# A change to a kernel

A Trainium2 kernel in raw Bass for eight cores. Each change is traced through the code before it is run; then its result is given, and at the end why.

## The inputs

From the reference program:

~~~python
kernel_name = 'mk_seq_preln_d1_jaxref_r8_61cbba'
_drawn_inputs = setup_inputs
def setup_inputs(seed: int=0):
    np.random.seed(seed)
    _w = jnp.asarray
    def _L0_attn_setup():
        import jax, jax.numpy as jnp
        import numpy as np
        B, S, D = (4, 256, 128)
        H, K = (16, 64)
        EPS = 0.001
        key = jax.random.key(seed)
        ks = jax.random.split(key, 11)
        s = 0.02
        return {'x': jax.random.normal(ks[0], (B, S, D), jnp.float32), 'Wq': jax.random.normal(ks[1], (D, H, K), jnp.float32) * s, 'bq': jnp.zeros((H, K), jnp.float32), 'Wk': jax.random.normal(ks[2], (D, H, K), jnp.float32) * s, 'bk': jnp.zeros((H, K), jnp.float32), 'Wv': jax.random.normal(ks[3], (D, H, K), jnp.float32) * s, 'bv': jnp.zeros((H, K), jnp.float32), 'Wo': jax.random.normal(ks[4], (H, K, D), jnp.float32) * s, 'bo': jnp.zeros((D,), jnp.float32), 'gamma': jnp.ones((D,), jnp.float32), 'beta': jnp.zeros((D,), jnp.float32)}
    _L0_attn_in = _L0_attn_setup()
    def _L0_ffn_setup():
        import jax, jax.numpy as jnp
        import numpy as np
        B, S, D = (4, 256, 128)
        EXP = 4
        H = EXP * D
        E = 8
        TOP_K = 2
        key = jax.random.key(seed)
        ks = jax.random.split(key, 8)
        scale1 = 1.0 / np.sqrt(D)
        scale2 = 1.0 / np.sqrt(H)
        x = jax.random.normal(ks[0], (B, S, D), dtype=jnp.float32)
        W1 = jax.random.uniform(ks[1], (E, D, H), jnp.float32, -scale1, scale1)
        b1 = jax.random.uniform(ks[2], (E, H), jnp.float32, -scale1, scale1)
        W2 = jax.random.uniform(ks[3], (E, H, D), jnp.float32, -scale2, scale2)
        b2 = jax.random.uniform(ks[4], (E, D), jnp.float32, -scale2, scale2)
        Wr = jax.random.uniform(ks[5], (D, E), jnp.float32, -scale1, scale1)
        br = jax.random.uniform(ks[6], (E,), jnp.float32, -scale1, scale1)
        return {'input_emb': x, 'W1': W1, 'b1': b1, 'W2': W2, 'b2': b2, 'Wr': Wr, 'br': br}
    _L0_ffn_in = _L0_ffn_setup()
    _d = {'L0_attn_x': _L0_attn_in['x'], 'L0_attn_Wq': _L0_attn_in['Wq'], 'L0_attn_bq': _L0_attn_in['bq'], 'L0_attn_Wk': _L0_attn_in['Wk'], 'L0_attn_bk': _L0_attn_in['bk'], 'L0_attn_Wv': _L0_attn_in['Wv'], 'L0_attn_bv': _L0_attn_in['bv'], 'L0_attn_Wo': _L0_attn_in['Wo'], 'L0_attn_bo': _L0_attn_in['bo'], 'L0_attn_gamma': _L0_attn_in['gamma'], 'L0_attn_beta': _L0_attn_in['beta'], 'L0_ffn_W1': _L0_ffn_in['W1'], 'L0_ffn_b1': _L0_ffn_in['b1'], 'L0_ffn_W2': _L0_ffn_in['W2'], 'L0_ffn_b2': _L0_ffn_in['b2'], 'L0_ffn_Wr': _L0_ffn_in['Wr'], 'L0_ffn_br': _L0_ffn_in['br']}
    _x0 = _d['L0_attn_x']
    _d['L0_attn_x'] = jax.random.normal(jax.random.fold_in(jax.random.key(seed), 1), (4, 1024, 128), dtype=_x0.dtype)
    del _x0
    return _d
def setup_inputs(seed=0):
    import zlib
    import numpy as np
    out = dict(_drawn_inputs(seed))
    spreads = {'L0_attn_bq': (0.0, 0.8),
     'L0_attn_bk': (0.0, 0.8),
     'L0_attn_bv': (0.0, 0.1),
     'L0_attn_bo': (0.0, 0.1),
     'L0_attn_gamma': (1.0, 0.2),
     'L0_attn_beta': (0.0, 0.1)}
    factors = {'L0_attn_Wq': 8.0,
     'L0_attn_Wk': 8.0,
     'L0_attn_Wv': 8.0,
     'L0_ffn_b1': 7.641,
     'L0_ffn_b2': 6.454}
    for name, (base, spread) in spreads.items():
        noise = np.random.default_rng([zlib.crc32(name.encode()), seed]).standard_normal(out[name].shape)
        drawn = base * np.exp(spread * noise) if base else spread * noise
        out[name] = jnp.asarray(drawn.astype(out[name].dtype))
    for name, factor in factors.items():
        out[name] = (out[name] * factor).astype(out[name].dtype)
    return out
~~~

## The kernel

This version passes the check below. Parts that the changes do not touch are left out, as marked.

~~~python
from contextlib import ExitStack
import numpy as np
import concourse.bass as bass
from concourse import mybir
ALU = mybir.AluOpType
ACT = mybir.ActivationFunctionType
AX = mybir.AxisListType
F32 = mybir.dt.float32
F16 = mybir.dt.float16
BF16 = mybir.dt.bfloat16
P = 128
CORES = 8
HEADS, HEAD = 16, 64
HK = HEADS * HEAD
EXPERTS, HIDDEN = 8, 512
PAIRS = HEADS // 2
KEYS, QUERIES = 1024, 512
KT, QT = KEYS // P, QUERIES // P
HALF = QUERIES // 2
HT = HALF // P
FC = HIDDEN // P
UNITS = EXPERTS * FC
ATTN_EPS, LN_EPS = 1e-3, 1e-5
SCALE = HEAD ** -0.5
HEADROOM = 8.0
# ... lines 26 to 28 left out
COLS = DUP0 + 4
G0, BETA0, BO0, BR0 = 0, P, 2 * P, 3 * P
ROWS = BR0 + EXPERTS
WF = 2 * P
SLOTS_STAGE = 4
LATE = 9
STEPS = 8
TOTAL = PAIRS * STEPS
LAG = 3
RING = 4
STACKS = 3
SPLIT = PAIRS - 2
def step_parts(g):
    p, s = divmod(g, STEPS)
    if p < SPLIT:
        return p, s // 4, range(2 * (s % 4), 2 * (s % 4) + 2), 0, QUERIES
    half, r = divmod(g - SPLIT * STEPS, STEPS)
    return SPLIT + r // 4, r // 2 % 2, range(4 * (r % 2), 4 * (r % 2) + 4), half * HALF, HALF
def closes(g):
    return step_parts(g)[2][-1] == KT - 1
CLOSING = [g for g in range(TOTAL) if closes(g)]
CLOSED = {(step_parts(g)[0], step_parts(g)[3] // HALF): n + 1 for n, g in enumerate(CLOSING)}
CLOSE_BANK = [6] * (2 * SPLIT) + [6, 5] * 3 + [6, 4]
FIRST_USE = {}
# ... lines 53 to 56 left out
FIRST = [(0, "k0"), (0, "q"), (0, "k1"), (1, "k0"), (1, "k1"), (1, "q"), (0, "v0")]
FIRST_BANK = [2, 3, 6, 7, 2, 3, 6]
BY_BANK6 = (0, "v1")
BY_POOL = FIRST[2:]
# ... lines 61 to 71 left out
CTX_BEHIND, LAST_USE = ("ctx", PAIRS - 1, 0), ("ctx", PAIRS - 1, 1)
PROJ = list(FIRST)
USES = [("proj",) + FIRST[3], ("rows", 0, 0)]
# ... lines 75 to 82 left out
PROJ_AT = {what: i for i, what in enumerate(PROJ)}
LOW_AT = {what: i for i, what in enumerate(what for what in PROJ if what not in BY_POOL)}
ROWS_AT = {what[1:]: i for i, what in enumerate(u for u in USES if u[0] == "rows")}
CTX_AT = {what[1:]: i for i, what in enumerate(u for u in USES if u[0] == "ctx")}
FIRST_MAX, NATURAL_MAX = 8, 6
NATURAL = set(range(NATURAL_MAX)) | set(range(8, 12))
MAX_DONE = [8, 8, 9, 10, 12, 14, 15, 16]
MAX_FASTER = 44
def max_tiles(g):
    def done(i):
        if i < 0:
            return FIRST_MAX
        return MAX_DONE[i] if i < STEPS else min(i + 9 + max(0, min(i - MAX_FASTER, 4)), 8 * PAIRS)
    return range(done(g - 1), done(g))
UNIT, UNIT_BEFORE = {}, {}
_last = {}
def _take(use, unit):
    UNIT[use], UNIT_BEFORE[use] = unit, _last.get(unit)
    _last[unit] = use
# ... lines 102 to 107 left out
def scores_first(g):
    return g == 1
def close_first(g):
    return g >= TOTAL - 4
def low_by_vector(g):
    return (STEPS <= g < MAX_FASTER and g % 4 == 3) or g in (53, 55, 56, 58, 60, 61, 63)
def lows_done(g, by_vector):
    return sum(1 for i in range(g + 1) if low_by_vector(i) == by_vector)
LOADS_BEHIND_ROWS = {STEPS - 2: (1, 2), 2 * STEPS - 3: (3, 4), 3 * STEPS - 3: (5, 6), 4 * STEPS - 3: (7, 8)}
LATE_STEP = {min(4 + 6 * i, 50): i for i in range(LATE)}
WARM = 20
WARM_BETWEEN = 3, 2
HLAG = 6
HBUF = 8
SLOTS = 2 * UNITS
LOGITS, LOGITS_SHIFTED, LOGITS_EXP, ROUTING = (2, 29), (3, 30), (4, 32), (6, 34)
ROUTING_REST, ROUTING_T, B2_TERM = (8, 35), (14, UNITS + 14), (16, UNITS + 16)
CONTEXT_LEFT, PAIR_BEFORE_LAST = {2: TOTAL - 2, 3: TOTAL - 1}, 4
LAST_CTX, LAST_OUT, NORM_B, RESIDUAL_B, NORMALISE_B, X2_B = 5, 8, 11, 17, 22, 25
X2_BANK = (3, 7)
HIGH_A, LOW_B, HIGH_C = 0, 32, 64
STACK_ROWS = HIGH_C + EXPERTS
ROUTING_STACK = HLAG + FC, 36
def hidden_low_by_vector(u):
    return u % 4 == 3
def hidden_lows(u, by_vector):
    return sum(1 for i in range(u + 1) if hidden_low_by_vector(i) == by_vector)
def build_program():
    nc = bass.Bass("TRN2", target_bir_lowering=False)
    dram = {}
    for name, shape in (("x", [P, KT, P]), ("w_first", [P, 3, WF]), ("w_rest", [P, 3, HK - WF]),
                        ("cols", [P, COLS]), ("rows", [1, ROWS]), ("wr", [P, EXPERTS]),
                        ("b2", [EXPERTS, P]), ("late", [LATE, P, HK])):
        dram[name] = nc.dram_tensor(name, shape, F32, kind="ExternalInput").ap()
    out = nc.dram_tensor("out", [P, QT, P], F32, kind="ExternalOutput").ap()
    stack = ExitStack()
    with stack:
        def sb(name, shape, dt):
            return stack.enter_context(nc.sbuf_tensor(name, shape, dt))
        def sem(name):
            return stack.enter_context(nc.semaphore(name))
        psum = stack.enter_context(nc.psum_tensor("psum", [P, 8, 512], F32))
        ident, ident16 = sb("ident", [P, P], F32), sb("ident16", [P, P], F16)
        xb = sb("xb", [P, KT, P], F32)
        xn = sb("xn", [P, KT, P], F32)
        xT_hi, xT_lo = sb("xT_hi", [P, KEYS], F16), sb("xT_lo", [P, KEYS], F16)
        cols = sb("cols_sb", [P, COLS], F32)
        rows = sb("rows_sb", [P, ROWS], F32)
        wr_sb, b2_sb = sb("wr_sb", [P, EXPERTS], F32), sb("b2_sb", [STACK_ROWS, P], F32)
        b2_stack = sb("b2_stack", [STACK_ROWS, P], F16)
        neg_half = sb("neg_half", [P, KT], F32)
        stage = sb("stage", [P, SLOTS_STAGE, HK], F32)
        w_hi, w_lo = sb("w_hi", [P, 3, HK], F16), sb("w_lo", [P, 3, HK], F16)
        late_hi, late_lo = sb("late_hi", [P, LATE, HK], F16), sb("late_lo", [P, LATE, HK], F16)
        st, mv = sb("st", [P, KT, 6], F32), sb("mv", [P, KT, 2], F32)
        var_eps, rstd = sb("var_eps", [P, KT], F32), sb("rstd", [P, KT], F32)
        q_nat, k_nat = sb("q_nat", [P, 2, 2, QUERIES], F16), sb("k_nat", [P, 2, 2, KEYS], F16)
        q_both = sb("q_both", [P, STACKS, 2, 2, QUERIES], F16)
        q_stack, q_max = q_both[:, :, :, 0, :], q_both[:, :, :, 1, :]
        k_stack = sb("k_stack", [P, STACKS, 2, KEYS], F16)
        k_one = sb("k_one", [P, STACKS, 2, KEYS], F16)
        v_ext = sb("v_ext", [P, 2, KT, 2, V1 + 1], F16)
        mcol, mrow = sb("mcol", [P, 2, 2, QT], F32), sb("mrow", [QT, 2, 2, P], F16)
        probs, probs_lo = sb("probs", [P, RING, 2 * 512], F32), sb("probs_lo", [P, RING, 2 * 512], F16)
        rden = sb("rden", [P, 2, QT], F32)
        ctx = sb("ctx", [P, 2, QT, P], F32)
        cT_hi, cT_lo = sb("cT_hi", [P, PAIRS, QUERIES], F16), sb("cT_lo", [P, PAIRS, QUERIES], F16)
        y = sb("y", [P, QT, P], F32)
        st2, mv2 = sb("st2", [P, QT, 6], F32), sb("mv2", [P, 2, QT, 2], F32)
        var_eps2, rstd2 = sb("var_eps2", [P, 2, QT], F32), sb("rstd2", [P, 2, QT], F32)
        x2 = sb("x2", [P, QT, P], F32)
        x2T = sb("x2T", [P, QUERIES], F32)
        x2_hi, x2_lo = sb("x2_hi", [P, QUERIES], F16), sb("x2_lo", [P, QUERIES], F16)
        lg, lg2, ex, rest, wsel, rt = (sb(n, [P, QT, EXPERTS], F32)
                                       for n in ("lg", "lg2", "ex", "rest", "wsel", "rt"))
        top, rs = sb("top", [P, QT, 8], F32), sb("rs", [P, 2, QT], F32)
        rt_stack, rT = sb("rt_stack", [P, QT, STACK_ROWS], F16), sb("rT", [STACK_ROWS, QUERIES], F16)
        h32, h_lo = sb("h32", [P, HBUF, HALF], F32), sb("h_lo", [P, HBUF, HALF], F16)
        def high_half(ap):
            return ap.bitcast(BF16).rearrange("p (n two) -> p n two", two=2)[:, :, 1]
        s_x = [sem(f"x_loaded{i}") for i in range(2)]
        s_w0, s_w0r = sem("pair0_kq_weights_loaded"), sem("other_first_weights_loaded")
        s_table = sem("act_table_used")
        s_w1 = [sem(f"rest_of_{n}_weights_loaded") for n in "kqv"]
        s_cols, s_small = sem("bias_cols_loaded"), sem("small_loaded")
        s_late = [sem(f"late_loaded{i}") for i in range(SLOTS_STAGE)]
        s_ident16, s_b2_clear, s_b2_high, s_b2_low = (sem(n) for n in ("ident16_ready", "b2_cleared", "b2_hi_ready",
                                                                       "b2_lo_ready"))
        s_stack_clear, s_rt_high, s_rt_stack = (sem(n) for n in ("routing_stack_cleared", "routing_hi_ready",
                                                                 "routing_stack_ready"))
        s_ident0, s_ident, s_half = sem("ident_cleared"), sem("ident_ready"), sem("neg_half_ready")
        s_ones, s_one = sem("ones_rows_ready"), sem("ones_columns_ready")
        s_var, s_rstd = sem("ln1_variance"), sem("ln1_rstd")
        s_xn = sem("ln1_tile_done")
        s_xT, s_xTh, s_xTl = sem("xT_in_psum"), sem("xT_hi_ready"), sem("xT_lo_ready")
        s_w0h, s_w0l = sem("w0_hi_ready"), sem("w0_lo_ready")
        s_wh, s_whp, s_wl = sem("w_hi_ready"), sem("w_hi_by_gpsimd"), sem("w_lo_ready")
        s_lwh, s_lwl = sem("late_hi_ready"), sem("late_lo_ready")
        s_bo, s_beta = sem("bo_added"), sem("beta_added")
        s_pj, s_phi, s_plo = sem("projected"), sem("projection_hi"), sem("projection_lo")
        s_c32, s_plp = sem("projection_float32"), sem("projection_lo_by_gpsimd")
        s_kq = [sem(f"stacks_placed{b}") for b in range(STACKS)]
        s_lo1 = [sem(f"second_stacks_placed{b}") for b in range(STACKS)]
# ... lines 211 to 229 left out
        def low_done(what):
            if what in BY_POOL:
                return s_plp, BY_POOL.index(what) + 1
            return s_plo, LOW_AT[what] + 1
        def projection_read(what):
            if what == (0, "k1"):
                return s_c32, 1
            return (s_phi, PROJ_AT[what] + 1) if what in BY_POOL else low_done(what)
        def unit_free(use):
            before = UNIT_BEFORE[use]
            return (s_exp, before[1] + 1) if before[0] == "scores" else (s_red, before[1] + 1)
        def unit_banks(use):
            return psum[:, 2 * UNIT[use]:2 * UNIT[use] + 2, :]
        def chunk32(k):
            return probs[:, 1 + k % 6 // 2, k % 2 * 512:(k % 2 + 1) * 512]
        def bank7_free(use):
            before = USES[USES.index(use) - 1]
            if before[0] == "proj":
                return projection_read(before[1:])
            if before[0] == "rows":
                return s_mr, ROWS_AT[before[1:]] + 1
            return s_ctl, CTX_AT[before[1:]] + 1
        def placed_before(pair):
            return pair // STACKS + 1
        def stacks_placed(pair):
            return s_kq[pair % STACKS], 16 * 8 * placed_before(pair)
        def second_stacks_placed(pair):
            return s_lo1[pair % STACKS], 16 * 2 * placed_before(pair)
        def proj_bank(i):
            if PROJ[i] == BY_BANK6:
                return 6
            return FIRST_BANK[i] if i < len(FIRST) else 7
        WHICH = {"k": 0, "q": 1, "v": 2}
        def ctx_queries(pair, half):
            return slice(0, QUERIES) if pair < SPLIT else slice(HALF * half, HALF * (half + 1))
        FIRST_PART = [(slice(0, 2), slice(P, WF)), (2, slice(0, WF))]
        def pair_bias(pair, piece):
            c = (BQ0 if piece[0] == "q" else BK0) + pair
            return cols[:, c:c + 1]
        def sync_program(sp):
            for i in range(2):
                sp.dma_start(xb[:, QT * i:QT * (i + 1), :], dram["x"][:, QT * i:QT * (i + 1), :]).then_inc(s_x[i], 16)
            sp.dma_start(stage[:, 0:2, 0:P], dram["w_first"][:, 0:2, 0:P]).then_inc(s_w0, 16)
            sp.dma_start(cols[:], dram["cols"]).then_inc(s_cols, 16)
            sp.dma_start(stage[:, 0:2, P:WF], dram["w_first"][:, 0:2, P:WF]).then_inc(s_w0r, 16)
            sp.dma_start(stage[:, 2, 0:WF], dram["w_first"][:, 2, :]).then_inc(s_w0r, 16)
            for n in range(3):
                sp.dma_start(stage[:, n, WF:HK], dram["w_rest"][:, n, :]).then_inc(s_w1[n], 16)
            def load_late(i):
                sp.dma_start(stage[:, (3 + i) % SLOTS_STAGE, :], dram["late"][i]).then_inc(s_late[(3 + i) % SLOTS_STAGE], 16)
# ... lines 280 to 285 left out
            def place_k_high(pair):
                b = pair % STACKS
                sp.wait_ge(s_phi, PROJ_AT[pair, "k1"] + 1)
                for h in range(2):
                    r = slice(h * HEAD, (h + 1) * HEAD)
                    sp.dma_start(k_stack[0:HEAD, b, h, :], k_nat[r, pair % 2, 0, :]).then_inc(s_kq[b], 16)
                    sp.dma_start(k_stack[HEAD:P, b, h, :], k_nat[r, pair % 2, 0, :]).then_inc(s_kq[b], 16)
            def place_k_low(pair):
                b = pair % STACKS
                if pair == 0:
                    sp.wait_ge(*low_done((0, "k0")))
                sp.wait_ge(*low_done((pair, "k1")))
                for h in range(2):
                    sp.dma_start(k_one[0:HEAD, b, h, :],
                                 k_nat[h * HEAD:(h + 1) * HEAD, pair % 2, 1, :]).then_inc(s_lo1[b], 16)
            def place_q_high(pair):
                b = pair % STACKS
                sp.wait_ge(s_phi, PROJ_AT[pair, "q"] + 1)
                for h in range(2):
                    high = q_nat[h * HEAD:(h + 1) * HEAD, pair % 2, 0, :].unsqueeze(1).to_broadcast([HEAD, 2, QUERIES])
                    sp.dma_start(q_both[0:HEAD, b, h, :, :], high).then_inc(s_kq[b], 16)
            def place_q_low(pair):
                b = pair % STACKS
                sp.wait_ge(*low_done((pair, "q")))
                for h in range(2):
                    sp.dma_start(q_stack[HEAD:P, b, h, :],
                                 q_nat[h * HEAD:(h + 1) * HEAD, pair % 2, 1, :]).then_inc(s_kq[b], 16)
# ... lines 313 to 320 left out
            for g in range(TOTAL):
# ... lines 322 to 331 left out
                if g in LOADS_BEHIND_ROWS:
                    sp.wait_ge(s_row[0], 16 * (use[1] + 1))
                    for i in LOADS_BEHIND_ROWS[g]:
                        if i < SLOTS_STAGE:
                            sp.wait_ge(s_wl, i + 2)
                        else:
                            sp.wait_ge(s_lwl, i - SLOTS_STAGE + 1)
                        load_late(i)
            for a in range(2):
                sp.wait_ge(s_cb, EXPERTS * (a + 1))
                sp.dma_start(out[:, HT * a:HT * (a + 1), :], xb[:, HT * a:HT * (a + 1), :]).then_inc(s_out[a], 16)
            for a in range(2):
                sp.wait_ge(s_out[a], 16)
        def project(pe, what):
# ... lines 346 to 358 left out
            else:
                c = slice(512, 1024) if piece[:2] == "k1" else slice(0, 512)
                pe.matmul(psum[:, bank, :], wh, xT_hi[:, c], start=True, stop=False)
                if what == (0, "k0"):
                    pe.wait_ge(s_w0l, 1)
                pe.matmul(psum[:, bank, :], wl, xT_hi[:, c], start=False, stop=False)
                if what in ((0, "k0"), (0, "k1")):
                    pe.wait_ge(s_xTl, 1 + int(piece[1]))
                ins = pe.matmul(psum[:, bank, :], wh, xT_lo[:, c], start=False, stop=True)
            ins.then_inc(s_pj, 1)
        def tensor_program(pe):
            pe.wait_ge(s_ident, 1)
            def keep_warm(n):
                for i in range(n):
                    pe.matmul(psum[:, 5, 0:P], ident[:], ident[:], start=True, stop=True)
            keep_warm(WARM)
            for i in range(2):
                for t in range(QT):
                    pe.wait_ge(s_xn, QT * i + t + 1)
                    ins = pe.transpose(psum[:, i, t * P:(t + 1) * P], xn[:, QT * i + t, :], ident[:])
                ins.then_inc(s_xT, 1)
                keep_warm(WARM_BETWEEN[i])
            def max_tile(m):
                pair, h, t = m // 8, m // 4 % 2, m % 4
                b = pair % STACKS
                if m in NATURAL:
                    pe.wait_ge(s_phi, PROJ_AT[pair, "k1" if pair == 0 else "q"] + 1)
                    r = slice(h * HEAD, (h + 1) * HEAD)
                    q, k = q_nat[r, pair, 0, :], k_nat[r, pair, 0, :]
                else:
                    pe.wait_ge(*stacks_placed(pair))
# ... lines 390 to 396 left out
            def rows_of_max(pair, h):
                pe.wait_ge(s_red, 8 * pair + 4 * h + 4)
                pe.wait_ge(*bank7_free(("rows", pair, h)))
                pe.transpose(psum[0:QT, 7, 0:P], mcol[:, pair % 2, h, :], ident[:]).then_inc(s_mt, 1)
            def transpose_ctx(pair, half, use):
                pe.wait_ge(s_ctx, CLOSED[pair, half])
                pe.wait_ge(*bank7_free(use))
                for t in range(QT) if pair < SPLIT else range(HT * half, HT * (half + 1)):
                    ins = pe.transpose(psum[:, 7, t * P:(t + 1) * P], ctx[:, pair % 2, t, :], ident[:])
                ins.then_inc(s_ct, 1)
# ... lines 407 to 430 left out
            def third_unit_free(pe):
                pe.wait_ge(s_red, 8 * PAIRS)
                pe.wait_ge(s_exp, 1 + max(g for g in range(TOTAL) if UNIT["scores", g] == 2))
# ... lines 434 to 486 left out
            def transpose_x2(a):
                pe.wait_ge(s_x2, a + 1)
                if a == 0:
                    pe.wait_ge(s_exp, TOTAL)
                else:
                    pe.wait_ge(s_ctl, len(CTX_AT))
                for t in range(HT):
                    ins = pe.transpose(psum[:, X2_BANK[a], t * P:(t + 1) * P], x2[:, HT * a + t, :], ident[:])
                ins.then_inc(s_x2t, 1)
            def first_projection(i):
                if i == 0:
                    pe.wait_ge(s_xTh, 1)
                if i == 2:
                    pe.wait_ge(s_xTh, 2)
                if FIRST[i] in ((1, "k0"), (0, "v0")):
                    pe.wait_ge(s_wl, 1 if FIRST[i][0] == 1 else 2)
                if FIRST_BANK[i] in FIRST_BANK[:i]:
                    before = max(j for j in range(i) if FIRST_BANK[j] == FIRST_BANK[i])
                    pe.wait_ge(*projection_read(FIRST[before]))
                project(pe, FIRST[i])
            for i in range(3):
                first_projection(i)
            max_tile(0)
            max_tile(1)
            first_projection(3)
            first_projection(4)
            max_tile(2)
            first_projection(5)
# ... lines 515 to 520 left out
            for g in range(TOTAL + 1):
# ... lines 522 to 524 left out
                if use and use[0] == "proj":
                    if use[1] == 2 and use[2] in ("k0", "q", "v0"):
                        pe.wait_ge(s_wl, 3 + WHICH[use[2][0]])
                    if use[1:] == BY_BANK6:
                        pe.wait_ge(*projection_read((0, "v0")))
# ... lines 530 to 563 left out
            def transpose_routing(a):
                pe.wait_ge(s_rt_stack, a + 1)
                pe.wait_ge(s_ident16, 1)
                for t in range(HT):
                    ins = pe.transpose(psum[0:STACK_ROWS, 6, t * P // 2:(t + 1) * P // 2].bitcast(F16),
                                       rt_stack[:, HT * a + t, :], ident16[:])
                ins.then_inc(s_rtt, 1)
            def b2_term(a):
                pe.wait_ge(s_rts, a + 1)
                pe.wait_ge(s_b2_low, 1)
                for t in range(HT):
                    ins = pe.matmul(psum[:, 6, t * P:(t + 1) * P], rT[:, (HT * a + t) * P:(HT * a + t + 1) * P],
                                    b2_stack[:], start=True, stop=True)
                ins.then_inc(s_b2, 1)
# ... lines 578 to 637 left out
                    transpose_routing(u // UNITS)
                if u in B2_TERM:
                    b2_term(u // UNITS)
                if u >= HLAG:
                    second_product(u - HLAG)
        def scalar_program(act):
            act.wait_ge(s_half, 1)
            nc.scalar.activation(rt[:, 0, :], neg_half[:], ACT.Copy).then_inc(s_table, 1)
            def first_weights_high(part):
                n, c = FIRST_PART[part]
                act.wait_ge(s_w0r, 32)
                nc.scalar.activation(w_hi[:, n, c], stage[:, n, c], ACT.Copy).then_inc(s_wh, 1)
            def x_high(i):
                act.wait_ge(s_xT, i + 1)
                nc.scalar.activation(xT_hi[:, i * 512:(i + 1) * 512], psum[:, i, :], ACT.Copy).then_inc(s_xTh, 1)
            def projection_high(what):
                i = PROJ_AT[what]
                pair, piece = what
                act.wait_ge(s_pj, i + 1)
                src = psum[:, proj_bank(i), :]
                bias = None
                if piece[0] != "v":
                    bias = pair_bias(pair, piece)
                if what == (0, "k1"):
                    nc.scalar.activation(k_nat[:, 0, 0, 512:1024], src, ACT.Identity, bias=bias).then_inc(s_phi, 1)
                    nc.scalar.activation(chunk32(0), src, ACT.Identity, bias=bias).then_inc(s_c32, 1)
                    return
                if what in BY_POOL:
                    k = BY_POOL.index(what)
                    if bias is None:
                        nc.scalar.activation(chunk32(k), src, ACT.Copy).then_inc(s_c32, 1)
                    else:
                        nc.scalar.activation(chunk32(k), src, ACT.Identity, bias=bias).then_inc(s_c32, 1)
                if piece[0] == "v":
                    c = int(piece[1])
                    if pair >= 2:
                        last = max(g for g in range(TOTAL) if step_parts(g)[0] == pair - 2)
                        act.wait_ge(s_pv, last + 1)
                    nc.scalar.activation(v_ext[:, pair % 2, 4 * c:4 * c + 4, :, 0:HEAD],
                                         src.rearrange("p (t h k) -> p t h k", t=4, h=2), ACT.Copy).then_inc(s_phi, 1)
                    return
                if pair >= 2:
                    act.wait_ge(*stacks_placed(pair - 2))
                if (pair, piece) == (2, "k0"):
                    act.wait_ge(s_mx, NATURAL_MAX)
                if (pair, piece) == (3, "k0"):
                    act.wait_ge(s_mx, 12)
                if piece == "q":
                    nc.scalar.activation(q_nat[:, pair % 2, 0, :], src, ACT.Identity, bias=bias).then_inc(s_phi, 1)
                else:
                    c = int(piece[1])
                    nc.scalar.activation(k_nat[:, pair % 2, 0, c * 512:(c + 1) * 512], src, ACT.Identity,
                                         bias=bias).then_inc(s_phi, 1)
            def rows_of_max(pair, h):
                i = ROWS_AT[pair, h]
                act.wait_ge(s_mt, i + 1)
                if pair >= 2:
                    act.wait_ge(s_row[h], 16 * (pair - 1))
                nc.scalar.activation(mrow[:, pair % 2, h, :], psum[0:QT, 7, 0:P], ACT.Copy,
                                     bias=HEADROOM / SCALE, scale=-1.0).then_inc(s_mr, 1)
                act.wait_ge(s_mr, i + 1)
                act.dma_start(q_max[HEAD:HEAD + 1, pair % STACKS, h, :], mrow[:, pair % 2, h, :]).then_inc(s_row[h], 16)
            def ctx_high(pair, half):
                q = ctx_queries(pair, half)
                act.wait_ge(s_ct, CTX_AT[pair, half] + 1)
                nc.scalar.activation(cT_hi[:, pair, q], psum[:, 7, q], ACT.Identity,
                                     bias=cols[:, BV0 + pair:BV0 + pair + 1]).then_inc(s_cth, 1)
            act.wait_ge(s_w0, 16)
            nc.scalar.activation(w_hi[:, 0:2, 0:P], stage[:, 0:2, 0:P], ACT.Copy).then_inc(s_w0h, 1)
            x_high(0)
            first_weights_high(0)
            x_high(1)
            first_weights_high(1)
            act.wait_ge(s_cols, 16)
            for i in range(6):
                projection_high(FIRST[i])
            rows_of_max(0, 0)
            projection_high(FIRST[6])
            def read_bank7(use):
                if use and use[0] == "proj":
                    projection_high(use[1:])
                elif use and use[0] == "rows":
                    rows_of_max(use[1], use[2])
                elif use and use[0] == "ctx":
                    ctx_high(use[1], use[2])
            for g in range(TOTAL):
                use = through_bank7(g)
                if not scores_first(g) and use != CTX_BEHIND:
                    read_bank7(use)
                act.wait_ge(s_S, g + 1)
                if g >= RING:
                    act.wait_ge(s_pv, g - RING + 1)
                elif g > 0:
                    act.wait_ge(s_plp, min(2 * g, len(BY_POOL)))
                nc.scalar.activation(probs[:, g % RING, :],
                                     unit_banks(("scores", g)).rearrange("p a b -> p (a b)"),
                                     ACT.Exp, scale=SCALE).then_inc(s_exp, 1)
                if scores_first(g) or use == CTX_BEHIND:
                    read_bank7(use)
                if g in LATE_STEP:
                    i = LATE_STEP[g]
                    act.wait_ge(s_late[(3 + i) % SLOTS_STAGE], 16 * (i // SLOTS_STAGE + 1))
                    nc.scalar.activation(late_hi[:, i, :], stage[:, (3 + i) % SLOTS_STAGE, :], ACT.Copy).then_inc(s_lwh, 1)
            def x2_high(a):
                act.wait_ge(s_x2t, a + 1)
                q = slice(a * HALF, (a + 1) * HALF)
                nc.scalar.activation(x2_hi[:, q], psum[:, X2_BANK[a], 0:HALF], ACT.Copy).then_inc(s_x2h, 1)
            def x2_full(a):
                q = slice(a * HALF, (a + 1) * HALF)
                act.wait_ge(s_x2l, a + 1)
                nc.scalar.activation(x2T[:, q], psum[:, X2_BANK[a], 0:HALF], ACT.Copy).then_inc(s_x2f, 1)
            def logits_exp(a):
                act.wait_ge(s_lgr, a + 1)
                tt = slice(HT * a, HT * (a + 1))
                nc.scalar.activation(ex[:, tt, :], lg2[:, tt, :], ACT.Exp).then_inc(s_le, 1)
            def routing_copy(a):
                act.wait_ge(s_rtt, a + 1)
                nc.scalar.activation(rT[:, a * HALF:(a + 1) * HALF], psum[0:STACK_ROWS, 6, 0:HALF // 2].bitcast(F16),
                                     ACT.Copy).then_inc(s_rts, 1)
# ... lines 757 to 759 left out
            for u in range(SLOTS):
                act.wait_ge(s_h, u + 1)
                if u >= HBUF:
                    act.wait_ge(s_w2, u - HBUF + 1)
                s = u % UNITS
                nc.scalar.activation(h32[:, u % HBUF, :], psum[:, u % 3, 0:HALF], ACT.Relu,
                                     bias=cols[:, B10 + s:B10 + s + 1]).then_inc(s_h32, 1)
                if u == LOGITS_EXP[0]:
                    logits_exp(0)
# ... lines 769 to 777 left out
        def gpsimd_program(pool):
            nc.gpsimd.memset(ident[:], 0.0).then_inc(s_ident0, 1)
            nc.gpsimd.memset(neg_half[:], -0.5).then_inc(s_half, 1)
            pool.wait_ge(s_ident0, 1)
            nc.gpsimd.affine_select(out=ident[:], in_=ident[:], compare_op=ALU.not_equal, fill=1.0, base=0,
                                    pattern=[[-1, P]], channel_multiplier=1).then_inc(s_ident, 1)
            pool.wait_ge(s_half, 1)
            pool.wait_ge(s_ident, 1)
            two_ones = float(np.array([1, 1], np.float16).view(np.float32)[0])
            for b in range(STACKS):
                nc.gpsimd.memset(k_one[HEAD:HEAD + 1, b, :, :].rearrange("p h k -> p (h k)").bitcast(F32),
                                 two_ones).then_inc(s_ones, 1)
            pool.wait_ge(s_ones, STACKS)
            def first_root(i):
                pool.wait_ge(s_var, i + 1)
                tt = slice(QT * i, QT * (i + 1))
                nc.gpsimd.tensor_tensor(rstd[:, tt], var_eps[:, tt], neg_half[:, tt], ALU.pow).then_inc(s_rstd, 1)
            def weights_high(n):
                pool.wait_ge(s_w1[n], 16)
                nc.gpsimd.tensor_copy(w_hi[:, n, WF:HK], stage[:, n, WF:HK]).then_inc(s_whp, 1)
            def first_weights_low(part):
                n, c = FIRST_PART[part]
                pool.wait_ge(s_wh, part + 1)
                nc.gpsimd.tensor_tensor(w_lo[:, n, c], stage[:, n, c], w_hi[:, n, c], ALU.subtract).then_inc(s_wl, 1)
            def weights_low(n):
                c = slice(WF, HK)
                pool.wait_ge(s_whp, 1 + n)
                nc.gpsimd.tensor_tensor(w_lo[:, n, c], stage[:, n, c], w_hi[:, n, c], ALU.subtract).then_inc(s_wl, 1)
            def projection_low(what):
                k = BY_POOL.index(what)
                pair, piece = what
                pool.wait_ge(s_c32, k + 1)
                pool.wait_ge(s_phi, PROJ_AT[what] + 1)
                if piece[0] == "v":
                    c = int(piece[1])
                    ve = v_ext[:, pair % 2, 4 * c:4 * c + 4, :, :]
                    nc.gpsimd.tensor_tensor(ve[:, :, :, HEAD + 1:V1],
                                            chunk32(k).rearrange("p (t h k) -> p t h k", t=4, h=2),
                                            ve[:, :, :, 0:HEAD], ALU.subtract).then_inc(s_plp, 1)
                    return
                nat, o = (q_nat[:, pair % 2], 0) if piece == "q" else (k_nat[:, pair % 2], int(piece[1]) * 512)
                nc.gpsimd.tensor_tensor(nat[:, 1, o:o + 512], chunk32(k), nat[:, 0, o:o + 512],
                                        ALU.subtract).then_inc(s_plp, 1)
            first_root(0)
            first_root(1)
            pool.wait_ge(s_w0l, 1)
            for part in range(2):
                first_weights_low(part)
            weights_high(0)
            weights_low(0)
            for what in BY_POOL[:4]:
                projection_low(what)
            weights_high(1)
            weights_low(1)
            projection_low(BY_POOL[4])
            def add_rows():
                pool.wait_ge(s_small, 80)
                nc.gpsimd.tensor_copy(ident16[:], ident[:]).then_inc(s_ident16, 1)
                nc.gpsimd.tensor_copy(b2_stack[:], b2_sb[:]).then_inc(s_b2_high, 1)
                pool.wait_ge(s_ident16, 1)
                pool.wait_ge(s_b2_high, 1)
                c = slice(HIGH_C, HIGH_C + EXPERTS)
                nc.gpsimd.tensor_tensor(b2_stack[c, :], b2_sb[c, :], b2_stack[c, :], ALU.subtract).then_inc(s_b2_low, 1)
                pool.wait_ge(s_b2_low, 1)
                pool.wait_ge(s_xT, 2)
                pool.wait_ge(s_xn, QT)
                own = slice(0, QT)
                nc.gpsimd.tensor_tensor(xn[:, own, :], xn[:, own, :],
                                        rows[:, BO0:BO0 + P].unsqueeze(1).to_broadcast([P, QT, P]), ALU.add).then_inc(s_bo, 1)
                nc.gpsimd.tensor_tensor(xb[:, own, :], xb[:, own, :],
                                        rows[:, BETA0:BETA0 + P].unsqueeze(1).to_broadcast([P, QT, P]),
                                        ALU.add).then_inc(s_beta, 1)
            def root(a, which):
                pool.wait_ge(s_v2, 2 * a + which + 1)
                tt = slice(HT * a, HT * (a + 1))
                nc.gpsimd.tensor_tensor(rstd2[:, which, tt], var_eps2[:, which, tt], neg_half[:, tt],
                                        ALU.pow).then_inc(s_r2, 1)
            for g in range(TOTAL):
# ... lines 856 to 859 left out
                if g == TOTAL - 2:
                    root(0, 1)
                    pool.wait_ge(s_x2, 1)
                if not low_by_vector(g):
                    pool.wait_ge(s_exp, g + 1)
                    p = probs[:, g % RING, :]
                    nc.gpsimd.tensor_tensor(probs_lo[:, g % RING, :], p, high_half(p), ALU.subtract).then_inc(s_lop, 1)
                if g == STEPS - 2:
                    weights_high(2)
                    weights_low(2)
                if g in LATE_STEP:
                    i = LATE_STEP[g]
                    pool.wait_ge(s_lwh, i + 1)
                    nc.gpsimd.tensor_tensor(late_lo[:, i, :], stage[:, (3 + i) % SLOTS_STAGE, :], late_hi[:, i, :],
                                            ALU.subtract).then_inc(s_lwl, 1)
            for u in range(SLOTS):
# ... lines 876 to 879 left out
                if not hidden_low_by_vector(u):
                    pool.wait_ge(s_h32, u + 1)
                    h = h32[:, u % HBUF, :]
                    nc.gpsimd.tensor_tensor(h_lo[:, u % HBUF, :], h, high_half(h), ALU.subtract).then_inc(s_hlp, 1)
        def vector_program(dve):
            links = [0]
            def link(ins):
                links[0] += 1
                ins.then_inc(s_ch, 1)
                dve.wait_ge(s_ch, links[0])
            def variance(tiles, st_, mv_, ve, eps):
                for t in tiles:
                    ins = nc.vector.bn_aggr(mv_[:, t, :], st_[:, t, :])
                link(ins)
                tt = slice(tiles[0], tiles[-1] + 1)
                return nc.vector.tensor_scalar(ve[:, tt], mv_[:, tt, 1], eps, None, ALU.add)
            nc.vector.memset(v_ext[:, :, :, :, HEAD:HEAD + 1], 1.0).then_inc(s_one, 1)
            nc.vector.memset(b2_sb[:], 0.0).then_inc(s_b2_clear, 1)
            nc.vector.memset(rt_stack[:], 0.0).then_inc(s_stack_clear, 1)
            def statistics(i):
                tiles = range(QT * i, QT * (i + 1))
                dve.wait_ge(s_x[i], 16)
                for t in tiles:
                    ins = nc.vector.bn_stats(st[:, t, :], xb[:, t, :])
                link(ins)
                variance(tiles, st, mv, var_eps, LN_EPS).then_inc(s_var, 1)
            def normalise(i):
                dve.wait_ge(s_rstd, i + 1)
                for t in range(QT * i, QT * (i + 1)):
                    nc.vector.tensor_scalar(xn[:, t, :], xb[:, t, :], mv[:, t, 0:1], rstd[:, t:t + 1],
                                            ALU.subtract, ALU.mult).then_inc(s_xn, 1)
            def x_low(i):
                dve.wait_ge(s_xTh, i + 1)
                c = slice(i * 512, (i + 1) * 512)
                nc.vector.tensor_tensor(xT_lo[:, c], psum[:, i, :], xT_hi[:, c], ALU.subtract).then_inc(s_xTl, 1)
            def projection_low(what):
                i = PROJ_AT[what]
                pair, piece = what
                dve.wait_ge(s_phi, i + 1)
                src = psum[:, proj_bank(i), :]
                if piece[0] == "v":
                    c = int(piece[1])
                    ve = v_ext[:, pair % 2, 4 * c:4 * c + 4, :, :]
                    nc.vector.tensor_tensor(ve[:, :, :, HEAD + 1:V1], src.rearrange("p (t h k) -> p t h k", t=4, h=2),
                                            ve[:, :, :, 0:HEAD], ALU.subtract).then_inc(s_plo, 1)
                    return
                if pair >= 2:
                    dve.wait_ge(*(stacks_placed if piece == "q" else second_stacks_placed)(pair - 2))
                if piece == "q":
                    hi, lo, bias = q_nat[:, pair % 2, 0, :], q_nat[:, pair % 2, 1, :], pair_bias(pair, piece)
                else:
                    o = slice(int(piece[1]) * 512, (int(piece[1]) + 1) * 512)
                    hi, lo, bias = k_nat[:, pair % 2, 0, o], k_nat[:, pair % 2, 1, o], pair_bias(pair, piece)
                nc.vector.scalar_tensor_tensor(lo, src, bias, hi, ALU.add, ALU.subtract).then_inc(s_plo, 1)
            def reduce_tile(m):
                pair, h, t = m // 8, m // 4 % 2, m % 4
                dve.wait_ge(s_mx, m + 1)
                if t == 0 and pair >= 2:
                    dve.wait_ge(s_mt, ROWS_AT[pair - 2, h] + 1)
                nc.vector.reduce_max(mcol[:, pair % 2, h, t:t + 1], unit_banks(("max", m)), AX.XY).then_inc(s_red, 1)
            def ctx_low(pair, half):
                q = ctx_queries(pair, half)
                dve.wait_ge(s_cth, CTX_AT[pair, half] + 1)
                nc.vector.scalar_tensor_tensor(cT_lo[:, pair, q], psum[:, 7, q], cols[:, BV0 + pair:BV0 + pair + 1],
                                               cT_hi[:, pair, q], ALU.add, ALU.subtract).then_inc(s_ctl, 1)
            def close_context(g):
# ... lines 946 to 952 left out
                nc.vector.reciprocal(rden[:, n % 2, 0:nt], ps[:, :, HEAD]).then_inc(s_rc, 1)
                dve.wait_ge(s_rc, n + 1)
                t0 = q0 // P
                nc.vector.tensor_tensor(ctx[:, pair % 2, t0:t0 + nt, h * HEAD:(h + 1) * HEAD], ps[:, :, 0:HEAD],
                                        rden[:, n % 2, 0:nt].unsqueeze(2).to_broadcast([P, nt, HEAD]),
                                        ALU.mult).then_inc(s_ctx, 1)
            def probs_low(g):
                dve.wait_ge(s_exp, g + 1)
                p = probs[:, g % RING, :]
                nc.vector.tensor_tensor(probs_lo[:, g % RING, :], p, high_half(p), ALU.subtract).then_inc(s_lod, 1)
            statistics(0)
            statistics(1)
            normalise(0)
            normalise(1)
            dve.wait_ge(s_w0h, 1)
            nc.vector.tensor_tensor(w_lo[:, 0:2, 0:P], stage[:, 0:2, 0:P], w_hi[:, 0:2, 0:P],
                                    ALU.subtract).then_inc(s_w0l, 1)
            x_low(0)
            x_low(1)
            dve.wait_ge(s_cols, 16)
            for i in range(2):
                projection_low(FIRST[i])
            for m in range(FIRST_MAX):
                reduce_tile(m)
            def attention_step(g):
                if g > 0:
                    for m in max_tiles(g - 1):
                        reduce_tile(m)
                use = through_bank7(g)
                if use and use[0] == "proj":
# ... lines 983 to 996 left out
            def attn_norm(a):
# ... lines 998 to 1000 left out
                nc.vector.tensor_tensor(y[:, tt, :], psum[:, 4 + a, 0:HALF].rearrange("p (t d) -> p t d", t=HT),
                                        xn[:, tt, :], ALU.add).then_inc(s_y, 1)
                dve.wait_ge(s_y, a + 1)
                for t in range(HT * a, HT * (a + 1)):
# ... lines 1005 to 1025 left out
            def normalise2(a):
                dve.wait_ge(s_r2, 2 * a + 2)
                for t in range(HT * a, HT * (a + 1)):
                    ins = nc.vector.tensor_scalar(x2[:, t, :], xb[:, t, :], mv2[:, 1, t, 0:1], rstd2[:, 1, t:t + 1],
                                                  ALU.subtract, ALU.mult)
                ins.then_inc(s_x2, 1)
            def x2_low(a):
                dve.wait_ge(s_x2h, a + 1)
                q = slice(a * HALF, (a + 1) * HALF)
                nc.vector.tensor_tensor(x2_lo[:, q], psum[:, X2_BANK[a], 0:HALF], x2_hi[:, q],
                                        ALU.subtract).then_inc(s_x2l, 1)
# ... lines 1037 to 1047 left out
            def routing(a):
                tiles = range(HT * a, HT * (a + 1))
                dve.wait_ge(s_le, a + 1)
                for t in tiles:
                    ins = nc.vector.max(top[:, t, :], ex[:, t, :])
                link(ins)
            def routing_rest(a):
# ... lines 1055 to 1065 left out
                nc.vector.tensor_tensor(rt[:, tt, :], wsel[:, tt, :], rs[:, 1, tt].unsqueeze(2).to_broadcast(wide),
                                        ALU.mult).then_inc(s_rt, 1)
            def routing_stack(a):
                tt = slice(HT * a, HT * (a + 1))
                dve.wait_ge(s_stack_clear, 1)
                dve.wait_ge(s_rt, a + 1)
                high = rt_stack[:, tt, HIGH_A:HIGH_A + EXPERTS]
                nc.vector.tensor_copy(rt_stack[:, tt, HIGH_C:HIGH_C + EXPERTS], rt[:, tt, :])
                nc.vector.tensor_copy(high, rt[:, tt, :]).then_inc(s_rt_high, 1)
                dve.wait_ge(s_rt_high, a + 1)
                nc.vector.tensor_tensor(rt_stack[:, tt, LOW_B:LOW_B + EXPERTS], rt[:, tt, :], high,
                                        ALU.subtract).then_inc(s_rt_stack, 1)
            def add_b2(a):
                tt = slice(HT * a, HT * (a + 1))
                dve.wait_ge(s_b2, a + 1)
                dve.wait_ge(s_cb, EXPERTS * a + 2)
                nc.vector.tensor_tensor(xb[:, tt, :], psum[:, 6, 0:HALF].rearrange("p (t d) -> p t d", t=HT),
                                        xb[:, tt, :], ALU.add).then_inc(s_acc, 1)
            def add_expert(ge):
                a, e = divmod(ge, EXPERTS)
# ... lines 1086 to 1097 left out
            def hidden_low(u):
                dve.wait_ge(s_h32, u + 1)
                h = h32[:, u % HBUF, :]
                nc.vector.tensor_tensor(h_lo[:, u % HBUF, :], h, high_half(h), ALU.subtract).then_inc(s_hlv, 1)
# ... lines 1102 to 1144 left out
        with nc.Block() as block:
            @block.sync
            def _(sp):
                sync_program(sp)
            @block.scalar
            def _(act):
                scalar_program(act)
            @block.gpsimd
            def _(pool):
                gpsimd_program(pool)
            @block.tensor
            def _(pe):
                tensor_program(pe)
            @block.vector
            def _(dve):
                vector_program(dve)
    return nc
def kernel(L0_attn_x, L0_attn_Wq, L0_attn_bq, L0_attn_Wk, L0_attn_bk, L0_attn_Wv, L0_attn_bv, L0_attn_Wo,
# ... lines 1163 to 1165 left out
    def columns(b):
        return np.asarray(b).reshape(-1, P).T
# ... lines 1168 to 1171 left out
    twice = [np.tile(np.asarray(b)[h], 2)[:, None] for b in (L0_attn_bk, L0_attn_bq) for h in range(2)]
# ... lines 1173 to 1189 left out
~~~

## The check

Each version is built for the chip and then run in the instruction-level simulator with its race detector on. The run must end, and the outputs must be finite and agree with the reference within bounds. A version can fail by a data race, a semaphore race, a deadlock, NaN or inf, wrong values, a read of memory that it has not written, or a refusal by the build. The simulator fills memory that was never written with NaN and refuses most reads of bytes that still belong to an earlier tile.

## Change 1, to the kernel above

~~~diff
--- before.py
+++ after.py
@@ -125,6 +125,7 @@
 CONTEXT_LEFT, PAIR_BEFORE_LAST = {2: TOTAL - 2, 3: TOTAL - 1}, 4
 LAST_CTX, LAST_OUT, NORM_B, RESIDUAL_B, NORMALISE_B, X2_B = 5, 8, 11, 17, 22, 25
 X2_BANK = (3, 7)
+BY_SCALAR = (range(0, QT), range(KT - 2, KT))
 HIGH_A, LOW_B, HIGH_C = 0, 32, 64
 STACK_ROWS = HIGH_C + EXPERTS
 ROUTING_STACK = HLAG + FC, 36
@@ -161,6 +162,7 @@
         late_hi, late_lo = sb("late_hi", [P, LATE, HK], F16), sb("late_lo", [P, LATE, HK], F16)
         st, mv = sb("st", [P, KT, 6], F32), sb("mv", [P, KT, 2], F32)
         var_eps, rstd = sb("var_eps", [P, KT], F32), sb("rstd", [P, KT], F32)
+        minus_mean, shift = sb("minus_mean", [P, KT], F32), sb("shift", [P, KT], F32)
         q_nat, k_nat = sb("q_nat", [P, 2, 2, QUERIES], F16), sb("k_nat", [P, 2, 2, KEYS], F16)
         q_both = sb("q_both", [P, STACKS, 2, 2, QUERIES], F16)
         q_stack, q_max = q_both[:, :, :, 0, :], q_both[:, :, :, 1, :]
@@ -195,6 +197,7 @@
                                                                        "b2_lo_ready"))
         s_stack_clear, s_rt_high, s_rt_stack = (sem(n) for n in ("routing_stack_cleared", "routing_hi_ready",
                                                                  "routing_stack_ready"))
+        s_minus, s_shift, s_xn_act = sem("minus_mean_ready"), sem("shift_ready"), sem("tokens_by_scalar")
         s_ident0, s_ident, s_half = sem("ident_cleared"), sem("ident_ready"), sem("neg_half_ready")
         s_ones, s_one = sem("ones_rows_ready"), sem("ones_columns_ready")
         s_var, s_rstd = sem("ln1_variance"), sem("ln1_rstd")
@@ -374,7 +377,12 @@
             keep_warm(WARM)
             for i in range(2):
                 for t in range(QT):
-                    pe.wait_ge(s_xn, QT * i + t + 1)
+                    tile = QT * i + t
+                    by_scalar = [n for part in BY_SCALAR for n in part]
+                    if tile in by_scalar:
+                        pe.wait_ge(s_xn_act, 1 + by_scalar.index(tile))
+                    else:
+                        pe.wait_ge(s_xn, tile - QT + 1)
                     ins = pe.transpose(psum[:, i, t * P:(t + 1) * P], xn[:, QT * i + t, :], ident[:])
                 ins.then_inc(s_xT, 1)
                 keep_warm(WARM_BETWEEN[i])
@@ -647,6 +655,13 @@
                 n, c = FIRST_PART[part]
                 act.wait_ge(s_w0r, 32)
                 nc.scalar.activation(w_hi[:, n, c], stage[:, n, c], ACT.Copy).then_inc(s_wh, 1)
+            def normalise_by_scalar(i):
+                act.wait_ge(s_x[i], 16)
+                act.wait_ge(s_rstd, i + 1)
+                act.wait_ge(s_shift, i + 1)
+                for t in BY_SCALAR[i]:
+                    nc.scalar.activation(xn[:, t, :], xb[:, t, :], ACT.Identity, bias=shift[:, t:t + 1],
+                                         scale=rstd[:, t:t + 1]).then_inc(s_xn_act, 1)
             def x_high(i):
                 act.wait_ge(s_xT, i + 1)
                 nc.scalar.activation(xT_hi[:, i * 512:(i + 1) * 512], psum[:, i, :], ACT.Copy).then_inc(s_xTh, 1)
@@ -704,12 +719,16 @@
                                      bias=cols[:, BV0 + pair:BV0 + pair + 1]).then_inc(s_cth, 1)
             act.wait_ge(s_w0, 16)
             nc.scalar.activation(w_hi[:, 0:2, 0:P], stage[:, 0:2, 0:P], ACT.Copy).then_inc(s_w0h, 1)
+            normalise_by_scalar(0)
+            first_weights_high(0)
             x_high(0)
-            first_weights_high(0)
+            normalise_by_scalar(1)
             x_high(1)
+            act.wait_ge(s_cols, 16)
+            for i in range(3):
+                projection_high(FIRST[i])
             first_weights_high(1)
-            act.wait_ge(s_cols, 16)
-            for i in range(6):
+            for i in range(3, 6):
                 projection_high(FIRST[i])
             rows_of_max(0, 0)
             projection_high(FIRST[6])
@@ -792,6 +811,11 @@
                 pool.wait_ge(s_var, i + 1)
                 tt = slice(QT * i, QT * (i + 1))
                 nc.gpsimd.tensor_tensor(rstd[:, tt], var_eps[:, tt], neg_half[:, tt], ALU.pow).then_inc(s_rstd, 1)
+            def first_shift(i):
+                pool.wait_ge(s_rstd, i + 1)
+                tt = slice(QT * i, QT * (i + 1))
+                pool.wait_ge(s_minus, i + 1)
+                nc.gpsimd.tensor_tensor(shift[:, tt], minus_mean[:, tt], rstd[:, tt], ALU.mult).then_inc(s_shift, 1)
             def weights_high(n):
                 pool.wait_ge(s_w1[n], 16)
                 nc.gpsimd.tensor_copy(w_hi[:, n, WF:HK], stage[:, n, WF:HK]).then_inc(s_whp, 1)
@@ -818,13 +842,13 @@
                 nat, o = (q_nat[:, pair % 2], 0) if piece == "q" else (k_nat[:, pair % 2], int(piece[1]) * 512)
                 nc.gpsimd.tensor_tensor(nat[:, 1, o:o + 512], chunk32(k), nat[:, 0, o:o + 512],
                                         ALU.subtract).then_inc(s_plp, 1)
-            first_root(0)
-            first_root(1)
-            pool.wait_ge(s_w0l, 1)
-            for part in range(2):
-                first_weights_low(part)
+            for i in range(2):
+                first_root(i)
+                first_shift(i)
+            first_weights_low(0)
             weights_high(0)
             weights_low(0)
+            first_weights_low(1)
             for what in BY_POOL[:4]:
                 projection_low(what)
             weights_high(1)
@@ -840,7 +864,7 @@
                 nc.gpsimd.tensor_tensor(b2_stack[c, :], b2_sb[c, :], b2_stack[c, :], ALU.subtract).then_inc(s_b2_low, 1)
                 pool.wait_ge(s_b2_low, 1)
                 pool.wait_ge(s_xT, 2)
-                pool.wait_ge(s_xn, QT)
+                pool.wait_ge(s_xn_act, QT)
                 own = slice(0, QT)
                 nc.gpsimd.tensor_tensor(xn[:, own, :], xn[:, own, :],
                                         rows[:, BO0:BO0 + P].unsqueeze(1).to_broadcast([P, QT, P]), ALU.add).then_inc(s_bo, 1)
@@ -903,9 +927,11 @@
                     ins = nc.vector.bn_stats(st[:, t, :], xb[:, t, :])
                 link(ins)
                 variance(tiles, st, mv, var_eps, LN_EPS).then_inc(s_var, 1)
-            def normalise(i):
-                dve.wait_ge(s_rstd, i + 1)
-                for t in range(QT * i, QT * (i + 1)):
+                tt = slice(QT * i, QT * (i + 1))
+                nc.vector.tensor_scalar(minus_mean[:, tt], mv[:, tt, 0], -1.0, None, ALU.mult).then_inc(s_minus, 1)
+            def normalise():
+                dve.wait_ge(s_rstd, 2)
+                for t in range(QT, BY_SCALAR[1][0]):
                     nc.vector.tensor_scalar(xn[:, t, :], xb[:, t, :], mv[:, t, 0:1], rstd[:, t:t + 1],
                                             ALU.subtract, ALU.mult).then_inc(s_xn, 1)
             def x_low(i):
@@ -962,11 +988,10 @@
                 nc.vector.tensor_tensor(probs_lo[:, g % RING, :], p, high_half(p), ALU.subtract).then_inc(s_lod, 1)
             statistics(0)
             statistics(1)
-            normalise(0)
-            normalise(1)
             dve.wait_ge(s_w0h, 1)
             nc.vector.tensor_tensor(w_lo[:, 0:2, 0:P], stage[:, 0:2, 0:P], w_hi[:, 0:2, 0:P],
                                     ALU.subtract).then_inc(s_w0l, 1)
+            normalise()
             x_low(0)
             x_low(1)
             dve.wait_ge(s_cols, 16)
~~~

### Trace

1. The hunks in order.
 - Constant `BY_SCALAR = (range(0, QT), range(KT - 2, KT))`: tiles 0..3 and 6, 7.
 - Buffers `minus_mean`, `shift`, [128, 8] F32 each: 64 bytes per partition in total.
 - Semaphores `s_minus`, `s_shift`, `s_xn_act`.
 - PE transposes wait on `s_xn_act` or `s_xn` by tile.
 - New Scalar function `normalise_by_scalar`.
 - Scalar order: both normalise calls inserted, `first_weights_high(0)` moved before `x_high(0)`, `first_weights_high(1)` moved behind three `projection_high` calls.
 - New Pool function `first_shift`.
 - Pool order: `pool.wait_ge(s_w0l, 1)` gone, `first_weights_low(1)` moved behind `weights_low(0)`.
 - `add_rows` waits `s_xn_act` at QT.
 - Vector: `minus_mean` written in `statistics`; `normalise` covers tiles 4, 5 and moves behind the `w_lo` subtract.

2. Buffers and operands. Growth is 64 bytes, so no sum is made. `shift[:, t:t + 1]` and `rstd[:, t:t + 1]` are [128, 1] F32 pointer operands for bias and scale, which the Trainium skill's ScalarE page allows: it gives `func(scale * in + bias)` with per-partition pointers. With shift = -mean * rstd, xb * rstd + shift equals (xb - mean) * rstd. The value is right.

3. Is `minus_mean` written from a finished `mv`? `variance` ends its aggregates with `link(ins)`, which waits on `s_ch` before the Vector engine continues, and `mv` is not written afterwards for those tiles. Half 0 gives `s_minus` = 1, half 1 gives 2. Pool: `first_root(0)`, then `pool.wait_ge(s_rstd, 1)` and `pool.wait_ge(s_minus, 1)` before the multiply. That wait also covers the Pool-to-Pool read of `rstd`. Trip i = 1 uses 2 and 2 on columns 4..7. Settled by those two waits.

4. Scalar reads. `normalise_by_scalar(0)` waits `s_x[0]` 16, `s_rstd` 1, `s_shift` 1, then writes xn tiles 0..3, so `s_xn_act` reaches 4. The call with i = 1 waits 16, 2, 2 and writes tiles 6, 7, giving 5, 6. Vector waits `s_rstd` 2 and writes tiles 4, 5, giving `s_xn` 1, 2.

5. PE counts. `by_scalar` is [0, 1, 2, 3, 6, 7]. Tiles 0..3 wait `s_xn_act` 1..4; tiles 4, 5 wait `s_xn` 1, 2 from `tile - QT + 1`; tiles 6, 7 wait 5, 6. Each count names the right producer, and each semaphore has one incrementing engine in program order.

6. `add_rows` rewrites xn and xb for tiles 0..3. `pool.wait_ge(s_xn_act, QT)` means 4, all four Scalar reads of xb done. The PE reads of xn are covered by `pool.wait_ge(s_xT, 2)`. The Vector statistics reads of xb precede `s_var`, on which `first_root` waited. No gap there.

7. Could the new Scalar order deadlock? Scalar blocks in `x_high(0)` until PE transposes 0..3, which need `s_xn_act` 4 from earlier on Scalar and `s_ident` 1 from Pool's start. `first_weights_high(0)` needs only DMAs. `x_high(1)` needs tiles 4, 5 from Vector, which needs `s_w0h` (Scalar's first operation) and `s_rstd` 2. Then `projection_high(FIRST[0..2])` needs `s_pj` 1..3: PE needs `s_xTh`, `s_w0l`, `s_xTl`, all from Vector and earlier Scalar work. `first_weights_high(1)` follows with no Pool dependence. Pool's `first_weights_low(1)` waits `s_wh` 2 from it, and `projection_low` follows. There is no cycle among the printed lines.

8. The removed `pool.wait_ge(s_w0l, 1)`. It had ordered Vector's read of `stage[:, 0:2, 0:P]` before later refills of slots 0 and 1 through `s_wl`. Is that read still ordered? `load_late(1)` is behind `s_row[0]`, which follows `s_mt`, which follows PE work issued after `pe.wait_ge(s_w0l, 1)` in projection (0, "k0"). That path still orders it.

9. `s_wl` numbering. Before: `first_weights_low(0)` gave 1, `first_weights_low(1)` gave 2, `weights_low(0)` 3, `weights_low(1)` 4, `weights_low(2)` 5. Now `first_weights_low(0)` gives 1, `weights_low(0)` 2, `first_weights_low(1)` 3, `weights_low(1)` 4, `weights_low(2)` 5.
 - `load_late(1)` into slot 0 waits `i + 2` = 3: all of slot 0's readers on Pool are done.
 - `load_late(2)` waits 4 and `load_late(3)` waits 5: unchanged meaning.
 - PE for pair 2: `s_wl` at 3 + 0, 3 + 1, 3 + 2 for k, q, v: each at least the needed low half.
 - PE in `first_projection`: `pe.wait_ge(s_wl, 1 if FIRST[i][0] == 1 else 2)`. For (1, "k0") it is 1, correct. For (0, "v0") it is 2.

10. What does (0, "v0") need? `FIRST_PART[1]` is `(2, slice(0, WF))`, so `w_lo[:, 2, 0:256]`, the first V weights of pairs 0 and 1, is written only by `first_weights_low(1)`. `weights_low(n)` writes columns from WF up. That write now raises `s_wl` to 3, while PE still waits for 2, which `weights_low(0)` meets. The wait no longer covers its data. The V branch of `project` is left out, but a V projection of pair 0 in a high/low split reads those columns of `w_hi` and `w_lo`.

11. Does another printed wait order PE behind `s_wl` = 3? Bank 6 was used before by (0, "k1"), so PE waits `projection_read((0, "k1"))` = `s_c32` 1. Scalar raises that in `projection_high(FIRST[2])`, now before `first_weights_high(1)`, so it covers not even `w_hi[:, 2, 0:256]`. Banks 2 and 3 wait `s_plo`, from Vector. `max_tile(0)` waits `s_phi` 3, also before. A `rows_of_max` on PE would wait `s_phi` 4, covering `w_hi` but not Pool's `w_lo`. `stacks_placed(0)` needs eight DMAs whose waits are `s_phi` and `s_plo`.

12. The one route through Pool is `s_plp` 1: `projection_low(BY_POOL[0])` follows `first_weights_low(1)`, and SP's `place_k_low(0)` waits for it. PE would inherit that order only if it waited on `s_lo1` (scores), or on a high stack DMA that SP issues after `place_k_low`, before (0, "v0"). SP's call order and PE lines 515 to 520 are left out, so this is not certain. Scalar, however, runs `projection_high(FIRST[6])` ahead of its whole step loop, which suits V being projected before scores.

13. Forecast. The normalisation split holds together in counts and values. The renumbered `s_wl` leaves PE's (0, "v0") matmul reading `w_lo[:, 2, ...]` with no printed order against Pool's subtract that writes it. If PE arrives early, the bytes are unwritten NaN; if later, values are right but the pair is still unordered. The race detector should report PE against Pool on `w_lo`; an unwritten read is the lesser alternative, and the unseen order of step 12 is the only printed-line escape.

Verdict before the run: it fails with a data race (chance of passing: 9 in 100).

### Result

The version failed with a data race.

~~~text
RaceCondition: Single-core race (core 0)
READ(w_hi) without proper synchronization with prior op WRITE(w_hi) which is Activation instruction #16, but this READ is only synchronized with Activation instructions through #15.
Prior Instruction I-239 : ACT Activation out=[dt.float16@w_hi_set+2048:[[3072, 128], [1, 256]]] in=[dt.float32@stage_set+2048:[[4096, 128], [1, 256]], 0, 1, 0] func=ActivationFunctionType.Copy  update:S[w_hi_ready]++1
Current Instruction I-1226 :  PE Matmult out=[dt.float32@psum_set+3072:[[4096, 128], [1, 128]]] in=[dt.float16@w_hi_set+2048:[[3072, 128], [1, 128]], dt.float16@xT_hi_set:[[1024, 128], [1, 128]]] start_tensor_calc=True stop_tensor_calc=False tile_size=(128, 128) tile_position=(0, 0) 
~~~

## Trying a fix

Step 10 found this fault. I-239 is `first_weights_high(1)` filling `w_hi[:, 2, 0:256]`; I-1226 is PE's (0, "v0") matmul reading its first 128 columns. PE's `s_wl` count must be 3, behind `first_weights_low(1)` and hence behind `s_wh` 2.

~~~diff
--- before.py
+++ after.py
@@ -508,5 +508,5 @@
                     pe.wait_ge(s_xTh, 2)
                 if FIRST[i] in ((1, "k0"), (0, "v0")):
-                    pe.wait_ge(s_wl, 1 if FIRST[i][0] == 1 else 2)
+                    pe.wait_ge(s_wl, 1 if FIRST[i][0] == 1 else 3)
                 if FIRST_BANK[i] in FIRST_BANK[:i]:
                     before = max(j for j in range(i) if FIRST_BANK[j] == FIRST_BANK[i])
~~~

Count 3 orders PE behind Pool's `w_lo` write and, through `s_wh` 2, behind Scalar's `w_hi` write. No cycle appears: `first_weights_high(1)` needs only `s_pj` 1 to 3, all raised before (0, "v0"), and `weights_low(0)` needs a DMA. The pair 2 and refill counts still cover their data. The remaining risk is a second race in the reordered start, such as Vector's `stage` read, or a left-out line. It weighs lightly. Chance of passing: 88 in 100.

The patched version passed the check.

The run confirms that count 3 clears the reported race and that no later failure appears; no chip ran it. It cures the fault with the lowest count that serves: in this Pool sequence 3 is the first count that includes `first_weights_low(1)`. What it gives up is issuing (0, "v0") before that write and `weights_low(0)`. The forecast's "needs only `s_pj` 1 to 3" is incomplete: the function also waits for `s_w0r` 32, which `first_weights_high(0)` has already waited for, and Scalar waits for `s_cols` 16 shortly before it. Both come from DMAs, so no cycle arises. The printed lines show no other count to mend.

## Why change 1 failed

A count stands for whatever increments reach it, so reordering producers changes what a wait covers. Before the change Pool issued `first_weights_low(1)` second, so `s_wl` 2 implied `s_wh` 2 and protected both V halves. For `w_hi` the Scalar move mattered as well: before it, `first_weights_high(1)` preceded every `projection_high`, so PE's wait for `s_c32` 1 also covered that write. The rule follows from the code and the message. The Trainium skill's page "Trainium Architecture — The Big Picture" says that engines run independently unless a semaphore links them, so a chip could also multiply by unfinished weights (not run).

The trace in hindsight. The forecast was right. Step 10 decided it: `s_wl` 2 is now met by `weights_low(0)`. Step 11 also found the reported gap, that `s_c32` 1 "covers not even `w_hi[:, 2, 0:256]`".

Step 13 expected "PE against Pool on `w_lo`", but the message names PE against Activation on `w_hi`. The `w_lo` pair is likely unordered too, though no message shows it; the patched version orders both through `s_wl` 3.

Step 12 rested on left-out SP and PE order. The message settles one part: nothing ahead of I-1226 brought PE past Activation 15, so neither `s_phi` 4 nor Pool's `s_plp` 1 had ordered it. Step 10 inferred the V branch's reads, which I-1226 confirms for `w_hi`.

Step 7 has a small slip in "Scalar's first operation": the activation that raises `s_w0h` is Scalar's second, behind the one that raises `s_table`, which needs only `s_half` from Pool's start. Its conclusion of no deadlock is unaffected, and the passing run bears it out.

To carry over. When producers that share one counting semaphore are reordered, recompute for each waiter which increments its number now guarantees, including data it protected only transitively, such as `w_hi` through `s_wl`.
